# Rebalancing of the score-maximum slots over two auxiliary PSUM banks, a later slot for the second layer's denominator broadcast, and a per-tile start of the second layer's running sum

A Trainium2 kernel in raw Bass, reviewed for correctness before it was run.

## The reference

~~~python
import numpy as np
import jax
import jax.numpy as jnp
def _softmax(x, axis=-1):
    return jax.nn.softmax(x, axis=axis)
def _gelu(x):
    return jax.nn.gelu(x, approximate=True)
def _silu(x):
    return jax.nn.silu(x)
def _sigmoid(x):
    return jax.nn.sigmoid(x)
def _layernorm(x, axis=-1, eps=1e-5):
    m = jnp.mean(x, axis=axis, keepdims=True)
    v = jnp.var(x, axis=axis, keepdims=True)
    return (x - m) / jnp.sqrt(v + eps)
def _scatter_add(tgt, idx, src, axis=0):
    return tgt.at[idx].add(src)
def _segment_sum(src, seg, n):
    return jax.ops.segment_sum(src, seg, n)
kernel_name = 'mk_conv_seq_d2_conv_nchw256_95fe4f'
def setup_inputs(seed: int = 0):
    np.random.seed(seed)
    _w = jnp.asarray
    def _rec_inputs():
        import jax
        import jax.numpy as jnp
        _gk = jax.random.key(seed)
        x = -0.0002928 + 1 * jax.random.normal(jax.random.fold_in(_gk, 1), (4, 256, 64, 64), jnp.float32)
        return x
    x = _rec_inputs()
    def _L0_conv_setup():
        import jax, jax.numpy as jnp
        import numpy as np
        B, C, H, W = (4, 256, 64, 64)
        CQK = C // 8
        key = jax.random.key(seed)
        ks = jax.random.split(key, 4)
        scale = 0.02
        x = jax.random.normal(ks[0], (B, C, H, W), dtype=jnp.float32)
        Wq = jax.random.normal(ks[1], (CQK, C), dtype=jnp.float32) * scale
        bq = jnp.zeros((CQK,), dtype=jnp.float32)
        Wk = jax.random.normal(ks[2], (CQK, C), dtype=jnp.float32) * scale
        bk = jnp.zeros((CQK,), dtype=jnp.float32)
        Wv = jax.random.normal(ks[3], (C, C), dtype=jnp.float32) * scale
        bv = jnp.zeros((C,), dtype=jnp.float32)
        gamma = jnp.ones((1,), dtype=jnp.float32)
        return {'x': x, 'Wq': Wq, 'bq': bq, 'Wk': Wk, 'bk': bk, 'Wv': Wv, 'bv': bv, 'gamma': gamma}
    _L0_conv_all = _L0_conv_setup()
    _L0_conv_in = {k: v for k, v in _L0_conv_all.items() if k in ('Wq', 'bq', 'Wk', 'bk', 'Wv', 'bv', 'gamma', )}
    del _L0_conv_all
    def _L1_conv_setup():
        import jax, jax.numpy as jnp
        import numpy as np
        B, C, H, W = (8, 256, 64, 64)
        def conv1x1(x, w, b):
            return jnp.einsum('oc,nchw->nohw', w, x) + b[None, :, None, None]
        def maxpool2(x):
            return jax.lax.reduce_window(x, -jnp.inf, jax.lax.max, (1, 1, 2, 2), (1, 1, 2, 2), 'VALID')
        key = jax.random.key(seed)
        ks = jax.random.split(key, 10)
        d = C // 8
        dv = C // 2
        s = 0.05
        return {'x': jax.random.normal(ks[0], (B, C, H, W), jnp.float32), 'theta_w': jax.random.normal(ks[1], (d, C), jnp.float32) * s, 'theta_b': jax.random.normal(ks[2], (d,), jnp.float32) * s, 'phi_w': jax.random.normal(ks[3], (d, C), jnp.float32) * s, 'phi_b': jax.random.normal(ks[4], (d,), jnp.float32) * s, 'g_w': jax.random.normal(ks[5], (dv, C), jnp.float32) * s, 'g_b': jax.random.normal(ks[6], (dv,), jnp.float32) * s, 'out_w': jax.random.normal(ks[7], (C, dv), jnp.float32) * s, 'out_b': jax.random.normal(ks[8], (C,), jnp.float32) * s, 'gamma': jnp.array([0.3], jnp.float32)}
    _L1_conv_all = _L1_conv_setup()
    _L1_conv_in = {k: v for k, v in _L1_conv_all.items() if k in ('theta_w', 'theta_b', 'phi_w', 'phi_b', 'g_w', 'g_b', 'out_w', 'out_b', 'gamma', )}
    del _L1_conv_all
    return {
        "x": x,
        "L0_conv_Wq": _L0_conv_in["Wq"],
        "L0_conv_bq": _L0_conv_in["bq"],
        "L0_conv_Wk": _L0_conv_in["Wk"],
        "L0_conv_bk": _L0_conv_in["bk"],
        "L0_conv_Wv": _L0_conv_in["Wv"],
        "L0_conv_bv": _L0_conv_in["bv"],
        "L0_conv_gamma": _L0_conv_in["gamma"],
        "L1_conv_theta_w": _L1_conv_in["theta_w"],
        "L1_conv_theta_b": _L1_conv_in["theta_b"],
        "L1_conv_phi_w": _L1_conv_in["phi_w"],
        "L1_conv_phi_b": _L1_conv_in["phi_b"],
        "L1_conv_g_w": _L1_conv_in["g_w"],
        "L1_conv_g_b": _L1_conv_in["g_b"],
        "L1_conv_out_w": _L1_conv_in["out_w"],
        "L1_conv_out_b": _L1_conv_in["out_b"],
        "L1_conv_gamma": _L1_conv_in["gamma"],
    }
def reference(x, L0_conv_Wq, L0_conv_bq, L0_conv_Wk, L0_conv_bk, L0_conv_Wv, L0_conv_bv, L0_conv_gamma, L1_conv_theta_w, L1_conv_theta_b, L1_conv_phi_w, L1_conv_phi_b, L1_conv_g_w, L1_conv_g_b, L1_conv_out_w, L1_conv_out_b, L1_conv_gamma):
    import jax
    import jax.numpy as jnp
    def _L0_conv_ref(x, Wq, bq, Wk, bk, Wv, bv, gamma):
        import jax, jax.numpy as jnp
        import numpy as np
        B, C, H, W = (4, 256, 64, 64)
        CQK = C // 8
        b, c, h, w = x.shape
        n = h * w
        xf = x.reshape(b, c, n)
        q = jnp.einsum('oc,bcn->bon', Wq, xf) + bq[:, None]
        k = jnp.einsum('oc,bcn->bon', Wk, xf) + bk[:, None]
        v = jnp.einsum('oc,bcn->bon', Wv, xf) + bv[:, None]
        scores = jnp.einsum('bci,bcj->bij', q, k)
        attn = jax.nn.softmax(scores, axis=1)
        out = gamma * jnp.einsum('bcn,bnm->bcm', v, attn) + xf
        return out.reshape(b, c, h, w)
    def _L1_conv_ref(x, theta_w, theta_b, phi_w, phi_b, g_w, g_b, out_w, out_b, gamma):
        import jax, jax.numpy as jnp
        import numpy as np
        B, C, H, W = (8, 256, 64, 64)
        def conv1x1(x, w, b):
            return jnp.einsum('oc,nchw->nohw', w, x) + b[None, :, None, None]
        def maxpool2(x):
            return jax.lax.reduce_window(x, -jnp.inf, jax.lax.max, (1, 1, 2, 2), (1, 1, 2, 2), 'VALID')
        n, c, h, w = x.shape
        N, M = (h * w, h // 2 * (w // 2))
        theta = conv1x1(x, theta_w, theta_b).reshape(n, c // 8, N).transpose(0, 2, 1)
        phi = maxpool2(conv1x1(x, phi_w, phi_b)).reshape(n, c // 8, M)
        energy = jnp.einsum('nid,ndj->nij', theta, phi)
        attention = jax.nn.softmax(energy, axis=-1)
        g = maxpool2(conv1x1(x, g_w, g_b)).reshape(n, c // 2, M)
        out = jnp.einsum('ncj,nij->nci', g, attention)
        out = out.reshape(n, c // 2, h, w)
        out = conv1x1(out, out_w, out_b)
        return gamma * out + x
    def _gn(v, G=32, eps=1e-5):
        B_, C_, H_, W_ = v.shape
        g = v.reshape(B_, G, C_ // G, H_, W_)
        m = jnp.mean(g, axis=(2, 3, 4), keepdims=True)
        s = jnp.var(g, axis=(2, 3, 4), keepdims=True)
        return ((g - m) / jnp.sqrt(s + eps)).reshape(v.shape)
    def _ln_c(v, eps=1e-6):
        m = jnp.mean(v, axis=1, keepdims=True)
        s = jnp.var(v, axis=1, keepdims=True)
        return (v - m) / jnp.sqrt(s + eps)
    def _ln_t(v, eps=1e-5):
        m = jnp.mean(v, axis=-1, keepdims=True)
        s = jnp.var(v, axis=-1, keepdims=True)
        return (v - m) / jnp.sqrt(s + eps)
    def _to_tokens(v):
        B_, C_, H_, W_ = v.shape
        return v.reshape(B_, C_, H_ * W_).transpose(0, 2, 1)
    def _from_tokens(t, like):
        B_, C_, H_, W_ = like.shape
        return t.transpose(0, 2, 1).reshape(B_, C_, H_, W_)
    x = _L0_conv_ref(x, L0_conv_Wq, L0_conv_bq, L0_conv_Wk, L0_conv_bk, L0_conv_Wv, L0_conv_bv, L0_conv_gamma)
    x = _L1_conv_ref(x, L1_conv_theta_w, L1_conv_theta_b, L1_conv_phi_w, L1_conv_phi_b, L1_conv_g_w, L1_conv_g_b, L1_conv_out_w, L1_conv_out_b, L1_conv_gamma)
    return x
_drawn_inputs = setup_inputs
def setup_inputs(seed=0):
    import zlib
    import numpy as np
    out = dict(_drawn_inputs(seed))
    spreads = {'L0_conv_bq': (0.0, 0.8), 'L0_conv_bk': (0.0, 0.8), 'L0_conv_bv': (0.0, 0.1)}
    factors = {'L0_conv_Wq': 4.597,
     'L0_conv_Wk': 4.713,
     'L0_conv_Wv': 4.238,
     'L1_conv_theta_b': 8.0,
     'L1_conv_phi_b': 8.0,
     'L1_conv_g_b': 6.535,
     'L1_conv_out_b': 3.998}
    for name, (base, spread) in spreads.items():
        noise = np.random.default_rng([zlib.crc32(name.encode()), seed]).standard_normal(out[name].shape)
        drawn = base * np.exp(spread * noise) if base else spread * noise
        out[name] = jnp.asarray(drawn.astype(out[name].dtype))
    for name, factor in factors.items():
        out[name] = (out[name] * factor).astype(out[name].dtype)
    return out
~~~

## The kernel before

This version passed the check below.

Parts that the change does not touch are left out, as marked.

~~~python
from collections import namedtuple
from contextlib import ExitStack
import concourse.bass as bass
from concourse import mybir
B, C, N = 4, 256, 4096
P = 128
DK = C // 8
DV = C // 2
CT = C // P
R3 = 3 * DK
CH = 512
NCH = N // CH
SUBS = CH // P
IMG_W = 64
PW = IMG_W // 2
KT = (N // P, N // 4 // P)
KC = (N // CH, N // 4 // CH)
VT = (CT, 1)
WCOLS = 2 * P + C + DV
W_KQ, W_V, W_G = (0, P), 2 * P, 2 * P + C
COL_KQ, COL_BV, COL_BG, COL_BO, COL_G0, COL_G1 = (0, 1), 2, 4, 5, 7, 8
NCOLS = 9
PHASE = NCH * KT[0], NCH * KT[1]
IMAGE = sum(PHASE)
TILES = B * IMAGE
RING = 4
SRING = 3
AHEAD, SPLIT_AHEAD, SUM_AHEAD = 3, 2, 2
QSLOTS = 12
ASLOTS, PSLOTS = 4, 2
X0, X1, Y, S0, S1, S2, O0, A = range(8)
Job = namedtuple("Job", "name l b c k")
Entry = namedtuple("Entry", "place job")
# ... lines 34 to 45 left out
def wide(l, b, n):
    return l == 0 and n < NCH - 1
def gated(l, b):
    return l == 1 or b == 0
# ... lines 50 to 54 left out
def make_plan():
    before, during, bank = {}, {}, {}
    def on(job, at):
        bank[job] = at
        return job
    def maxima(l, b, n, kc, sub, at):
        return on(Job("ST", l, b, n, kc * SUBS + sub), at)
    def project0(b, c, banks):
        k, v0, v1 = banks
        return (on(Job("K0", 0, b, c, 0), k), Job("K0L", 0, b, c, 0),
                on(Job("V0", 0, b, c, 0), v0), Job("V0L", 0, b, c, 0),
                on(Job("V0", 0, b, c, 1), v1), Job("V0L", 0, b, c, 1))
    def rounding(l, b, c):
        return [Job("X", l, b, c, 0)] + [Job("XL", l, b, c, k) for k in range(CT)]
    def put(g, place, *jobs):
        for job in jobs:
            during.setdefault(g, []).append(Entry(place, job))
    turn = [X1, Y, S0, S1, S2]
    st_turn = [X0, O0, A]
    begin = [*rounding(0, 0, 0), *rounding(0, 0, 1)]
    for c in range(NCH):
        k, kl, v0, vl0, v1, vl1 = project0(0, c, [turn[(3 * c + i) % len(turn)] for i in range(3)])
        st = [maxima(0, 0, 0, c - 1, s, st_turn[(4 * c + s) % 3]) for s in range(SUBS)] if c else []
        begin += st[:2] + [k, v0, kl] + st[2:] + [vl0, v1, vl1]
        if c + 2 < NCH:
            begin += rounding(0, 0, c + 2)
    begin += [maxima(0, 0, 0, NCH - 1, s, (X0, O0, A, X1)[s]) for s in range(SUBS)]
    begin.append(on(Job("M", 0, 0, 0, 0), X0))
    before[0] = begin
    for b in range(B):
        more = b + 1 < B
        for n in range(NCH):
            g = tile_no(0, b, n)
            prev = chunk_before(0, b, n)
            if prev is not None:
                if wide(*prev):
                    for k in range(SUBS):
                        put(g + 1 + k, 1, Job("R", *prev, k))
                    put(g + 1 + SUBS, 1, Job("D2", *prev, 0))
                else:
                    put(g, 1, on(Job("D2", *prev, 0), X1))
                if prev[0] == 0:
                    c, h = prev[2], g + 1 + SUBS
                    put(h + 1, 1, Job("N", *prev, 0))
                    put(h + 3, 1, Job("N", *prev, 1))
                    put(h + 5, 1, Job("X", 1, b, c, 0))
                    put(h + 6, 1, Job("XL", 1, b, c, 0))
                    put(h + 8, 1, Job("XL", 1, b, c, 1))
                    put(h + 10, 1, on(Job("K1", 1, b, c, 0), X1))
                    put(h + 11, 1, Job("K1K", 1, b, c, 0), Job("K1Q", 1, b, c, 0))
                    put(h + 12, 1, Job("K1M", 1, b, c, 0), Job("K1L", 1, b, c, 0))
                    put(h + 13, 3, on(Job("G1", 1, b, c, 0), X1))
                    put(h + 15, 1, on(Job("T1", 1, b, c, 0), X1))
                    put(h + 16, 1, Job("T1L", 1, b, c, 0))
                else:
                    for k in range(CT):
                        put(g + 3 + 2 * k, 1, on(Job("Z", *prev, k), X1))
                        put(g + 3 + 1 + 2 * k, 1, Job("ZA", *prev, k))
            put(g + 22, 1, Job("XB", 0, b, n, 0))
            if n + 1 < NCH:
                steps = sorted([(t, 3 if t else 1, X0) for t in range(26) if t not in (3, 6)]
                               + [(t, 1, X1) for t in (8, 11, 14, 18 if n else 17, 22, 23, 24, 25)], key=lambda e: e[:2])
                for i, (t, place, at) in enumerate(steps):
                    put(g + t, place, maxima(0, b, n + 1, i // SUBS, i % SUBS, at))
                put(g + 27, 1, Job("M", 0, b, n + 1, 0))
            else:
                for i, (t, place, at) in enumerate([(t, 3, X0) for t in range(28)]):
                    put(g + t, place, maxima(1, b, i // SUBS, 0, i % SUBS, at))
                if more:
                    for c in range(2):
                        put(g + 20 + 5 * c, 1, Job("X", 0, b + 1, c, 0))
                        put(g + 21 + 5 * c, 1, Job("XL", 0, b + 1, c, 0))
                        put(g + 23 + 5 * c, 1, Job("XL", 0, b + 1, c, 1))
            if wide(0, b, n):
                put(g + KT[0] - SUM_AHEAD, 3, Job("PL", 0, b, n, 0))
            if wide(0, b, n):
                put(g + KT[0], 1, on(Job("D1", 0, b, n, 0), X1))
            else:
                put(g + KT[0] - 1, 2, on(Job("D1", 0, b, n, 0), X1))
        last, c = (0, b, NCH - 1), NCH - 1
        d2 = on(Job("D2", *last, 0), X0)
        k1, g1 = on(Job("K1", 1, b, c, 0), X0), on(Job("G1", 1, b, c, 0), S0)
        t1 = on(Job("T1", 1, b, c, 0), S0)
        st = [maxima(1, b, 0, 1, s, (X1, Y, S1, S2)[s]) for s in range(SUBS)]
        m0 = on(Job("M", 1, b, 0, 0), X1)
        add = [Job("N", *last, k) for k in range(CT)]
        rnd = rounding(1, b, c)
        k1k, k1q, k1m, k1l = (Job(name, 1, b, c, 0) for name in ("K1K", "K1Q", "K1M", "K1L"))
        t1l = Job("T1L", 1, b, c, 0)
        if more:
            k0, k0l, v00, v00l, v01, v01l = project0(b + 1, 0, (S1, Y, S0))
            k1_, k1_l, v10, v10l, v11, v11l = project0(b + 1, 1, (S2, X1, S1))
            k2, k2l, v20, v20l, v21, v21l = project0(b + 1, 2, (O0, Y, X1))
            before[tile_no(1, b, 0)] = [
                d2, k0, v00, *add, v01, *rnd, k0l, v00l, v01l, k1_, v10, k1_l, v10l, v11, v11l,
                k1, *rounding(0, b + 1, 2), k1k, g1, k1m, t1, *rounding(0, b + 1, 3), *st, k2, v20, m0,
                k1q, k1l, t1l, k2l, v20l]
        else:
            before[tile_no(1, b, 0)] = [d2, *add, *rnd, k1, k1k, g1, k1m, t1, *st, m0, k1q, k1l, t1l]
        for n in range(NCH):
            g = tile_no(1, b, n)
            if n:
                prev = (1, b, n - 1)
                put(g, 1, on(Job("D2", *prev, 0), X0))
                for k in range(CT):
                    put(g + 2 + 2 * k, 3, on(Job("Z", *prev, k), X0))
                    put(g + 2 + 1 + 2 * k, 3, Job("ZA", *prev, k))
                if n + 1 < NCH:
                    put(g, 1, Job("M", 1, b, n + 1, 0))
                if n in (4, 5):
                    for i in range(2):
                        put(g + 5 + i, 1, maxima(1, b, NCH - 1, 0, 2 * (n - 4) + i, X1))
            else:
                for s in range(SUBS):
                    put(g + s, 3, maxima(1, b, 1, 1, s, X0))
                put(g + 5, 1, Job("M", 1, b, 1, 0))
            put(g + KT[1] - 1, 2, on(Job("D1", 1, b, n, 0), X0))
            if n + 2 < NCH:
                for s, (t, place) in enumerate(((4, 3), (5, 3), (6, 3), (7, 3))):
                    put(g + t, place, maxima(1, b, n + 2, 1, s, Y))
            if more:
                if n < NCH - 1:
                    for s, (t, place, at) in enumerate(((2, 3, Y), (3, 3, Y), (5, 3, X0), (6, 3, X0))):
                        put(g + t, place, maxima(0, b + 1, 0, n, s, at))
                if n == NCH - 2:
                    for s in range(SUBS):
                        put(g + 4 + s, 3, maxima(0, b + 1, 0, NCH - 1, s, Y))
                if n == NCH - 1:
                    put(g, 1, Job("M", 0, b + 1, 0, 0))
        if more:
            g = tile_no(1, b, 0)
            put(g, 1, v21)
            put(g + 1, 1, v21l)
            k_at = {3: 2, 4: 8 + 3, 5: 16 + 4, 6: 32 + 1, 7: 40 + 1}
            v_at = {3: (5, 8), 4: (8 + 6, 16 + 1), 5: (24, 24 + 3),
                    6: (PHASE[1] + 8, PHASE[1] + 11), 7: (PHASE[1] + 14, PHASE[1] + 17)}
            for c in range(3, NCH):
                k, kl, v0, vl0, v1, vl1 = project0(b + 1, c, (X1, X1, X1))
                put(g + k_at[c], 3, k)
                put(g + k_at[c] + 2, 1, kl)
                put(g + v_at[c][0], 3, v0)
                put(g + v_at[c][0] + 2, 1, vl0)
                put(g + v_at[c][1], 3, v1)
                put(g + v_at[c][1] + 2, 1, vl1)
            for c, t in ((4, 4), (5, 8 + 4), (6, 16 + 5), (7, 24 + 6)):
                put(g + t, 1, Job("X", 0, b + 1, c, 0))
                put(g + t, 3, Job("XL", 0, b + 1, c, 0))
                put(g + t + 2, 1, Job("XL", 0, b + 1, c, 1))
    tail = (1, B - 1, NCH - 1)
    end = [on(Job("D2", *tail, 0), X0)]
    end += [on(Job("Z", *tail, k), (X0, X1)[k]) for k in range(CT)] + [Job("ZA", *tail, k) for k in range(CT)]
    for entries in during.values():
        entries.sort(key=lambda e: e.place)
    return before, during, end, bank
BEFORE, DURING, END, BANK = make_plan()
def job_order():
    for g in range(TILES):
        for job in BEFORE.get(g, ()):
            yield job
        for entry in DURING.get(g, ()):
            yield entry.job
    for job in END:
        yield job
USE, USES = {}, [0] * 8
ROUND, HIGH = {}, {}
LAST_READ = []
ROW_OF = {}
for _job in job_order():
# ... lines 223 to 225 left out
    if _job.name == "X":
        ROUND[_job] = len(ROUND)
        LAST_READ.append(Job("G1", 1, _job.b, _job.c, 0) if _job.l else Job("V0", 0, _job.b, _job.c, 1))
    if _job.name in ("M", "D2") and _job not in BANK and not (_job.name == "D2" and wide(*_job[1:4])):
        ROW_OF[_job] = sum(j.name == _job.name for j in ROW_OF)
    if _job.name in ("K0", "V0", "K1Q", "K1K", "T1"):
        HIGH[_job] = len(HIGH)
LAST_MAX, LAST_ON_Y, LAST_ON = {}, {}, {}
# ... lines 234 to 238 left out
for _g, _jobs in BEFORE.items():
    for _job in _jobs:
        if _job in BANK and BANK[_job] >= S0:
            LAST_ON[_g, BANK[_job]] = _job
def build(nc, x_d, w_d, wo_d, cols_d, y_d):
    f32, f32r = mybir.dt.float32, mybir.dt.float32r
    ALU, ACT, AX = mybir.AluOpType, mybir.ActivationFunctionType, mybir.AxisListType
# ... lines 246 to 248 left out
    spill_v = nc.dram_tensor("spill", [B, C, N], f32, kind="Internal").ap().rearrange("b (t p) n -> p (b t) n", p=P)
    ctx = ExitStack()
    with ctx:
        def sb(name, shape, dt=f32):
            return ctx.enter_context(nc.sbuf_tensor(name, shape, dt))
        def pb(name):
            return ctx.enter_context(nc.psum_tensor(name, [P, CH], f32))
        def sem(name):
            return ctx.enter_context(nc.semaphore(name))
# ... lines 258 to 262 left out
        vl = (sb("vl0", [P, KT[0], C], f32r), sb("vl1", [P, KT[1], DV], f32r))
        prob = sb("prob", [P, RING, CH])
        prob_h = sb("prob_h", [P, RING, CH], f32r)
        prob_l = sb("prob_l", [P, RING, CH], f32r)
        xh = [sb(f"xh{i}", [P, CT, CH], f32r) for i in range(2)]
        xl = [sb(f"xl{i}", [P, CT, CH], f32r) for i in range(2)]
        w_sb = prob[:, :, :].rearrange("p i c -> p (i c)")[:, 0:CT * WCOLS].rearrange("p (t m) -> p t m", t=CT)
        wh = sb("wh", [P, CT, WCOLS], f32r)
        wl = sb("wl", [P, CT, WCOLS], f32r)
# ... lines 272 to 290 left out
        o_ps = [pb(f"o_ps{i}") for i in range(2)]
        acc = pb("acc")
        aux = (pb("aux0"), pb("aux1"), o_ps[1], *s_ps, o_ps[0], acc)
        w_in, cols_in = sem("w_in"), sem("cols_in")
        xa_in = [sem(f"xa_in{i}") for i in range(ASLOTS)]
# ... lines 296 to 299 left out
        s_full, p_ready, ph_ready, pl_ready = sem("s_full"), sem("p_ready"), sem("ph_ready"), sem("pl_ready")
        av_done, acc_done = sem("av_done"), sem("acc_done")
        full = [sem(f"full{i}") for i in range(len(aux))]
        free = [sem(f"free{i}") for i in range(len(aux))]
# ... lines 304 to 332 left out
        def wait_scaled(eng, l, b, c):
            wait_free(eng, Job("D1" if wide(l, b, c) else "D2", l, b, c, 0))
        KQ_K, KQ_Q, NM = slice(0, 2 * DK), slice(2 * DK, R3), slice(R3, R3 + 2)
        Q_PAD = slice(2 * DK, P)
# ... lines 337 to 339 left out
        def _(sp):
# ... lines 341 to 364 left out
            def entry(job):
                name, l, b, c, k = job
                row = chunk_no(l, b, c)
                if name in ("N", "ZA") and k == CT - 1:
                    store_a(l, b, c)
                elif name == "XL" and l == 1 and k == CT - 1:
                    reload(0, b, c)
                elif name == "M" and job in ROW_OF:
                    i = ROW_OF[job]
                    sp.wait_ge(nm_turn, i + 1)
# ... lines 375 to 380 left out
            with nc.allow_non_contiguous_dma(reason="rows of one value per partition"):
                for g in range(TILES):
# ... lines 383 to 386 left out
                    for e in DURING.get(g, ()):
                        entry(e.job)
                        if e.job.name == "ZA" and e.job.k == CT - 1:
                            late.setdefault(g + 2, []).append(e.job)
                for job in END:
# ... lines 392 to 395 left out
        def _(pool):
# ... lines 397 to 404 left out
            def split_prob(h):
                i = h % RING
                pool.wait_ge(ph_ready, h + 1)
                wait(pool, av_done, h - RING + 1)
                nc.gpsimd.tensor_tensor(out=prob_l[:, i, :], in0=prob[:, i, :], in1=prob_h[:, i, :].bitcast(f32),
                                        op=ALU.subtract).then_inc(pl_ready, 1)
            def entry(job):
                name, l, b, c, k = job
                if name == "XL":
# ... lines 414 to 416 left out
                    nc.gpsimd.tensor_tensor(out=xl[r % 2][:, k, :], in0=src[:, k, :],
                                            in1=xh[r % 2][:, k, :].bitcast(f32),
                                            op=ALU.subtract).then_inc(xl_ready, 1)
                elif name == "N":
                    slot, _ = a_slot(0, b, c)
                    pool.wait_ge(xb_ready, CT * image0(b, c) + CT)
# ... lines 423 to 426 left out
                    nc.gpsimd.tensor_tensor(out=xa[slot][:, k, :], in0=osb[:, k, :], in1=xa[slot][:, k, :],
                                            op=ALU.add).then_inc(x1_ready, 1)
                elif name == "ZA":
                    slot, turn = a_slot(1, b, c)
                    pool.wait_ge(xa_in[slot], 16 * (turn + 1))
# ... lines 432 to 444 left out
        def _(act):
# ... lines 446 to 456 left out
            def exps(h):
                i, s = h % RING, h % SRING
                act.wait_ge(s_full, h + 1)
                wait(act, pl_ready, h - RING + 1)
                wait(act, acc_done, h - RING + 1)
                nc.scalar.activation(prob[:, i, :], s_ps[s][:, :], ACT.Exp).then_inc(p_ready, 1)
                wait(act, av_done, h - RING + 1)
                nc.scalar.activation(prob_h[:, i, :], s_ps[s][:, :], ACT.Exp).then_inc(ph_ready, 1)
            def copy_o(l, b, n):
                act.wait_ge(av_done, tile_no(l, b, n, KT[l] - 1) + 1)
                prev = chunk_before(l, b, n)
                if prev is not None:
                    if prev[0] == 0:
                        act.wait_ge(x1_ready, CT * image0(*prev[1:]) + CT)
# ... lines 471 to 473 left out
            def copy_acc(l, b, n):
                prev = chunk_before(l, b, n)
                if prev is not None:
                    wait_full(act, Job("D1", *prev, 0))
                act.wait_ge(acc_done, tile_no(l, b, n, KT[l] - 1) + 1)
                if not wide(l, b, n):
                    wait(act, y_ready, CT * (image0(b, n) - 1) + 1 if l and n else CT * NCH * b)
                nc.scalar.activation(psums[:, :] if wide(l, b, n) else zc[:, 0, :], acc[:, :],
                                     ACT.Copy).then_inc(psums_ready, 1)
            def biased(l, dst, src, rows):
                return nc.scalar.activation(dst, src, ACT.Identity, bias=cols[rows, COL_KQ[l]:COL_KQ[l] + 1])
            def entry(job):
                name, l, b, c, k = job
                bank = aux[BANK[job]] if job in BANK else None
                if name == "X":
# ... lines 489 to 497 left out
                    nc.scalar.activation(xh[r % 2][:, :, :], src[:, :, :], ACT.Copy).then_inc(xh_ready, 1)
                elif name == "XB":
                    slot, turn = a_slot(0, b, c)
                    act.wait_ge(xa_in[slot], 16 * (turn + 1))
                    if image0(b, c) < ASLOTS:
                        act.wait_ge(xl_ready, CT * ROUND[Job("X", 0, 0, c, 0)] + CT)
                    for ct in range(CT):
                        nc.scalar.activation(xa[slot][:, ct, :], xa[slot][:, ct, :], ACT.Identity,
                                             bias=gbv[:, ct:ct + 1]).then_inc(xb_ready, 1)
                elif name in ("K0", "K1Q"):
                    q = queries[:, q_slot(l, b, c), :]
                    if l:
# ... lines 510 to 515 left out
                    biased(l, q[0:DK, :], bank[KQ_Q, :], KQ_Q).then_inc(high_ready, 1)
                elif name == "K1K":
                    act.wait_ge(ppool_ready, image0(b, c) + 1)
                    biased(1, keys[1][KQ_K, c * P:(c + 1) * P], ppool[:, :], KQ_K).then_inc(high_ready, 1)
                elif name == "V0":
                    wait_full(act, job)
                    at = c * SUBS + 2 * k
                    nc.scalar.activation(vh[0][:, at:at + 2, :], bank[:, :].rearrange("p (t m) -> p t m", t=2),
                                         ACT.Copy).then_inc(high_ready, 1)
                    p = image0(b, c) + PSLOTS
                    if k == 1 and ASLOTS + PSLOTS <= p < B * NCH:
                        load_p(p)
                elif name == "T1":
                    wait_full(act, job)
                    nc.scalar.activation(vh[1][:, c, :], bank[:, 0:P], ACT.Copy).then_inc(high_ready, 1)
                elif name == "Z":
                    j = image0(b, c)
                    wait(act, y_ready, CT * (j - 1) + k + 1)
                    wait_full(act, Job("D1", 1, b, c, 0))
                    wait_full(act, job)
                    nc.scalar.activation(zc[:, k, :], bank[:, :], ACT.Identity, bias=cb[:, k:k + 1],
                                         scale=cols[:, COL_G1:COL_G1 + 1]).then_inc(free[BANK[job]], 1)
            act.wait_ge(act_setup, 2)
            act.wait_ge(dve_setup, 4)
            for g in range(TILES):
                l, b, n, t = tile_at(g)
                if t == 0 and g:
                    copy_o(*chunk_before(l, b, n))
                for job in BEFORE.get(g, ()):
                    entry(job)
                if t == KT[l] - SUM_AHEAD:
                    copy_acc(l, b, n)
                for h in begun_at(g, AHEAD):
                    exps(h)
                for e in DURING.get(g, ()):
                    entry(e.job)
            copy_o(1, B - 1, NCH - 1)
            for job in END:
                entry(job)
        @block.vector
        def _(dve):
            nc.vector.memset(keys[0][R3:P, :].bitcast(f32), 1.0)
            nc.vector.memset(keys[1][R3:P, :].bitcast(f32), 1.0)
            dve.wait_ge(w_in, 16)
            nc.vector.tensor_copy(wh[:, :, :], w_sb).then_inc(dve_setup, 1)
            dve.wait_ge(dve_setup, 1)
            nc.vector.tensor_tensor(out=wl[:, :, :], in0=w_sb, in1=wh[:, :, :].bitcast(f32),
                                    op=ALU.subtract).then_inc(dve_setup, 1)
            dve.wait_ge(cols_in, 32)
            dve.wait_ge(pool_setup, 2)
            nc.vector.tensor_copy(ident_r[:, :], ident[:, :])
            dve.wait_ge(pe_setup, 1)
            nc.vector.tensor_tensor(out=cb[:, :], in0=cols[:, COL_BO:COL_BO + CT], in1=aux[X0][:, 0:CT],
                                    op=ALU.add).then_inc(dve_setup, 1)
            dve.wait_ge(dve_setup, 3)
            nc.vector.tensor_scalar(cb[:, :], cb[:, :], cols[:, COL_G1:COL_G1 + 1], None,
                                    ALU.mult).then_inc(dve_setup, 1)
            def add_prob(h):
                l, b, n, t = tile_at(h)
                i = h % RING
                dve.wait_ge(p_ready, h + 1)
                if t == 0:
                    wait(dve, psums_ready, chunk_no(l, b, n))
                    prev = chunk_before(l, b, n)
                    if prev is not None and wide(*prev):
                        dve.wait_ge(low_sums, prev[1] * (NCH - 1) + prev[2] + 1)
                    if (h, A) in LAST_ON:
                        wait_free(dve, LAST_ON[h, A])
                elif t == 1:
                    nc.vector.tensor_tensor(out=acc[:, :], in0=prob[:, (h - 1) % RING, :], in1=prob[:, i, :],
                                            op=ALU.add).then_inc(acc_done, 2)
                else:
                    dve.wait_ge(acc_done, h)
                    nc.vector.tensor_tensor(out=acc[:, :], in0=prob[:, i, :], in1=acc[:, :],
                                            op=ALU.add).then_inc(acc_done, 1)
            def copy_o(b, n):
                dve.wait_ge(av_done, tile_no(0, b, n, KT[0] - 1) + 1)
                prev = chunk_before(0, b, n)
                if prev is not None:
                    if prev[0] == 0:
                        dve.wait_ge(x1_ready, CT * image0(*prev[1:]) + CT)
                    else:
                        wait_full(dve, Job("Z", *prev, CT - 1))
                nc.vector.tensor_copy(osb[:, 1, :], o_ps[1][:, :]).then_inc(o_dve, 1)
            def low(dst, src, scalar, hi):
                if scalar is None:
                    return nc.vector.tensor_tensor(out=dst, in0=src, in1=hi.bitcast(f32), op=ALU.subtract)
                return nc.vector.scalar_tensor_tensor(out=dst, in0=src, scalar=scalar, in1=hi.bitcast(f32),
                                                      op0=ALU.add, op1=ALU.subtract)
            def pool_max(dst, src):
                return nc.vector.tensor_reduce(
                    out=dst.rearrange("p (h w) -> p h w", w=PW),
                    in_=src.rearrange("p (h a w b) -> p h w a b", a=2, b=2, w=PW), axis=AX.XY, op=ALU.max)
            chained = [0]
            def chain(ins):
                ins.then_inc(mx_chain, 1)
                chained[0] += 1
                dve.wait_ge(mx_chain, chained[0])
            def maximum(job):
                _, l, b, n, k = job
                bank = aux[BANK[job]]
                kc, sub = divmod(k, SUBS)
                dst = mx1[:, n, sub, kc:kc + 1] if l else mx0[:, sub, kc:kc + 1]
                wait_full(dve, job)
                ins = nc.vector.tensor_reduce(out=dst, in_=bank[:, :], axis=AX.X, op=ALU.max)
                if LAST_MAX[l, b, n] != job:
                    ins.then_inc(free[BANK[job]], 1)
                    return
                chain(ins)
                nm = bank[:, 0:SUBS]
                chain(nc.vector.tensor_reduce(out=nm, in_=mx1[:, n, :, :] if l else mx0[:, :, :], axis=AX.X,
                                              op=ALU.max, negate=True))
                rows = Job("M", l, b, n, 0)
                if rows in BANK:
                    hi, lo = nm_wide[:, :, R3], nm_wide[:, :, R3 + 1]
                else:
                    hi, lo = nm_cols[:, 0:SUBS], nm_cols[:, SUBS:2 * SUBS]
                chain(nc.vector.tensor_copy(hi, nm))
                nc.vector.tensor_tensor(out=lo, in0=nm, in1=hi.bitcast(f32), op=ALU.subtract).then_inc(free[BANK[job]], 1)
                if rows not in BANK:
                    dve.wait_ge(free[BANK[job]], USE[job] + 1)
                    wait(dve, nm_in, 16 * SUBS * ROW_OF[rows])
                    nc.vector.transpose(out=nm_turned[:, :], in_=nm_cols[:, :].bitcast(f32)).then_inc(nm_turn, 1)
            def entry(job):
                name, l, b, c, k = job
                bank = aux[BANK[job]] if job in BANK else None
                if name == "ST":
                    maximum(job)
                elif name == "M" and job in BANK:
                    wait_full(dve, job)
                    nc.vector.tensor_copy(queries[NM, q_slot(l, b, c), :], bank[NM, :]).then_inc(
                        free[BANK[job]], 1)
                elif name == "PL":
                    dve.wait_ge(psums_ready, chunk_no(l, b, c) + 1)
                    nc.vector.tensor_tensor(out=psums_l[:, :], in0=acc[:, :], in1=psums[:, :].bitcast(f32),
                                            op=ALU.subtract).then_inc(low_sums, 1)
                elif name == "D1" and not wide(l, b, c):
                    wait_full(dve, job)
                    nc.vector.reciprocal(rsum[:, :], bank[:, 0:SUBS]).then_inc(free[BANK[job]], 1)
                elif name == "R":
                    sums = Job("D1", l, b, c, 0)
                    bank = aux[BANK[sums]]
                    wait_full(dve, sums)
                    at = slice(k * P, (k + 1) * P)
                    nc.vector.reciprocal(bank[:, at], bank[:, at]).then_inc(inverted, 1)
                elif name == "D2":
                    if job in BANK:
                        wait_full(dve, job)
# ... lines 664 to 670 left out
                    if l == 0:
                        for ct in range(CT):
                            if ct == 1:
                                dve.wait_ge(o_dve, image0(b, c) + 1)
                            nc.vector.scalar_tensor_tensor(
                                out=osb[:, ct, :], in0=osb[:, ct, :], scalar=cols[:, COL_G0:COL_G0 + 1],
                                in1=recip[:, :], op0=ALU.mult, op1=ALU.mult).then_inc(
                                    normed if ct == 0 else done, 1)
                    else:
                        if prev[0] == 0:
                            dve.wait_ge(x1_ready, CT * image0(*prev[1:]) + CT)
                        else:
                            wait_full(dve, Job("Z", *prev, CT - 1))
                        nc.vector.tensor_tensor(out=osb[:, 1, :], in0=osb[:, 0, :], in1=recip[:, :],
                                                op=ALU.mult).then_inc(done, 1)
                elif name == "G1":
                    wait_full(dve, job)
                    prev = image0(b, c) - 1
                    if prev >= 0:
                        wait_full(dve, Job("T1", 1, prev // NCH, prev % NCH, 0))
                    pool_max(gpool[:, :], bank[:, :]).then_inc(free[BANK[job]], 1)
                elif name == "K1":
                    wait_full(dve, job)
                    prev = image0(b, c) - 1
# ... lines 695 to 697 left out
                    pool_max(ppool[:, :], bank[KQ_K, :]).then_inc(ppool_ready, 1)
                elif name == "K1M":
                    at = slice(c * P, (c + 1) * P)
                    dve.wait_ge(high_ready, HIGH[Job("K1K", 1, b, c, 0)] + 1)
                    dve.wait_ge(ppool_ready, image0(b, c) + 1)
                    low(keys[1][LK, at], ppool[K1, :], cols[K1, COL_KQ[1]:COL_KQ[1] + 1],
                        keys[1][K1, at]).then_inc(key1_ready, 1)
                elif name in ("K0L", "K1L"):
                    src_job = Job(name[:2], l, b, c, 0)
                    bank = aux[BANK[src_job]]
# ... lines 708 to 714 left out
                    low(q[LQ, :], bank[KQ_Q, :], cols[KQ_Q, COL_KQ[l]:COL_KQ[l] + 1],
                        q[KQ_Q, :]).then_inc(free[BANK[src_job]], 1)
                elif name == "V0L":
                    src_job = Job("V0", 0, b, c, k)
                    at = c * SUBS + 2 * k
                    dve.wait_ge(high_ready, HIGH[src_job] + 1)
                    low(vl[0][:, at:at + 2, :], aux[BANK[src_job]][:, :].rearrange("p (t m) -> p t m", t=2), None,
                        vh[0][:, at:at + 2, :]).then_inc(free[BANK[src_job]], 1)
                elif name == "T1L":
                    src_job = Job("T1", 1, b, c, 0)
                    dve.wait_ge(high_ready, HIGH[src_job] + 1)
                    low(vl[1][:, c, :], aux[BANK[src_job]][:, 0:P], None,
                        vh[1][:, c, :]).then_inc(free[BANK[src_job]], 1)
            for g in range(TILES):
                l, b, n, t = tile_at(g)
                prev = chunk_before(l, b, n)
                if t == 0 and prev is not None and prev[0] == 0:
                    copy_o(*prev[1:])
                for job in BEFORE.get(g, ()):
                    entry(job)
                fresh = t == KT[l] - SUM_AHEAD
                if not fresh:
                    for h in begun_at(g, SUM_AHEAD):
                        add_prob(h)
# ... lines 739 to 746 left out
        def _(pe):
            mm = nc.tensor.matmul
            pe.wait_ge(cols_in, 32)
            for ct in range(CT):
                last = mm(aux[X0][:, ct:ct + 1], wo[:, ct * P:(ct + 1) * P], cols[:, COL_BG:COL_BG + 1],
                          start=True, stop=True)
            last.then_inc(pe_setup, 1)
# ... lines 754 to 769 left out
            def attend(h, ct):
                l, b, n, t = tile_at(h)
                if ct == 0:
                    if t == 0:
                        prev = chunk_before(l, b, n)
                        if prev is not None:
                            pe.wait_ge(o_act, chunk_no(l, b, n))
                            if prev[0] == 0:
                                pe.wait_ge(o_dve, image0(*prev[1:]) + 1)
                        if n == 0 and l == 0:
                            wait_free(pe, LAST_ON_Y[b])
                        if (h, O0) in LAST_ON:
# ... lines 782 to 804 left out
            def entry(job):
                if job not in BANK:
                    return
                name, l, b, c, k = job
                at, dst = BANK[job], aux[BANK[job]]
                wait(pe, free[at], USE[job])
                if at == Y and l == 1 or at == Y and b > 0:
                    pe.wait_ge(o_dve, image0(b if l else b - 1, NCH - 1) + 1)
                if at == O0 and b > 0:
                    pe.wait_ge(o_act, chunk_no(0, b - 1, NCH - 1) + 1)
                if name == "ST":
# ... lines 816 to 821 left out
                    last = mm(dst[:, :], queries[:, q_slot(l, b, c), sub * P:(sub + 1) * P],
                              keys[l][:, chunk(kc)], start=True, stop=True)
                elif name == "M":
                    wait_free(pe, LAST_MAX[l, b, c])
                    for s in range(SUBS):
                        last = mm(dst[0:R3 + 2, s * P:(s + 1) * P], nm_wide[:, s, :], ident_r[:, :], start=True, stop=True)
                elif name == "D1":
                    pe.wait_ge(psums_ready, chunk_no(l, b, c) + 1)
                    if wide(l, b, c):
# ... lines 831 to 833 left out
                    for s in range(0 if wide(l, b, c) else SUBS):
                        last = mm(dst[:, s:s + 1], zc[:, 0, s * P:(s + 1) * P], ones[:, 0:1], start=True, stop=True)
                elif name == "D2":
                    wait_free(pe, Job("D1", l, b, c, 0))
                    for s in range(SUBS):
                        last = mm(dst[:, s * P:(s + 1) * P], rsum[:, s:s + 1].broadcast_to([P, P]), ident[:, :],
                                  start=True, stop=True)
                elif name == "Z":
                    wait_scaled(pe, l, b, c)
                    last = mm(dst[:, :], wo[:, k * P:(k + 1) * P], osb[:, 1, :], start=True, stop=True)
                elif name in ("K0", "K1"):
                    last = conv(dst[:, :], W_KQ[l], P, ROUND[Job("X", l, b, c, 0)])
                elif name == "G1":
                    last = conv(dst[:, :], W_G, DV, ROUND[Job("X", 1, b, c, 0)])
                elif name == "T1":
                    wait_free(pe, Job("G1", 1, b, c, 0))
                    last = nc.tensor.transpose(dst[:, 0:P], gpool[:, :], ident[:, :])
                elif name == "V0":
                    r = ROUND[Job("X", 0, b, c, 0)]
                    pe.wait_ge(xl_ready, CT * r + CT)
# ... lines 854 to 865 left out
            for g in range(TILES):
# ... lines 867 to 875 left out
                for h in begun_at(g, AHEAD):
                    if not (fresh and h == g + SRING):
                        scores(h)
                entries_at(1)
# ... lines 880 to 888 left out
def kernel(x, L0_conv_Wq, L0_conv_bq, L0_conv_Wk, L0_conv_bk, L0_conv_Wv, L0_conv_bv, L0_conv_gamma,
# ... lines 890 to 917 left out
    ins = [nc.dram_tensor(k, a.shape, f32, kind="ExternalInput").ap() for k, a in arrays.items()]
    y = nc.dram_tensor("y", (B, C, N), f32, kind="ExternalOutput").ap()
# ... lines 920 to 923 left out
~~~

## The change

The change smooths the load on the tensor and vector engines. In layer 0 it moves one of the 32 score-maximum jobs per chunk from bank X0 to X1 and respaces the X1 jobs over the quiet part of the chunk, so that the last maximum falls at place 1 of tile 25 instead of place 3. In layer 1 the D2 broadcast is issued later in its tile, behind the attention work. The layer 1 row sum now starts with a copy of the first probability tile into `acc`, so that each tile releases its `prob` slot by itself instead of the first two being added together.

~~~diff
--- before.py
+++ after.py
@@ -111,10 +111,10 @@
                         put(g + 3 + 2 * k, 1, on(Job("Z", *prev, k), X1))
                         put(g + 3 + 1 + 2 * k, 1, Job("ZA", *prev, k))
             put(g + 22, 1, Job("XB", 0, b, n, 0))
             if n + 1 < NCH:
-                steps = sorted([(t, 3 if t else 1, X0) for t in range(26) if t not in (3, 6)]
-                               + [(t, 1, X1) for t in (8, 11, 14, 18 if n else 17, 22, 23, 24, 25)], key=lambda e: e[:2])
+                steps = sorted([(t, 3 if t else 1, X0) for t in range(25) if t not in (3, 6)]
+                               + [(t, 1, X1) for t in (8, 9, 11, 13, 14, 22, 23, 24, 25)], key=lambda e: e[:2])
                 for i, (t, place, at) in enumerate(steps):
                     put(g + t, place, maxima(0, b, n + 1, i // SUBS, i % SUBS, at))
                 put(g + 27, 1, Job("M", 0, b, n + 1, 0))
             else:
@@ -154,9 +154,9 @@
         for n in range(NCH):
             g = tile_no(1, b, n)
             if n:
                 prev = (1, b, n - 1)
-                put(g, 1, on(Job("D2", *prev, 0), X0))
+                put(g, 3, on(Job("D2", *prev, 0), X0))
                 for k in range(CT):
                     put(g + 2 + 2 * k, 3, on(Job("Z", *prev, k), X0))
                     put(g + 2 + 1 + 2 * k, 3, Job("ZA", *prev, k))
                 if n + 1 < NCH:
@@ -580,9 +580,11 @@
                     if prev is not None and wide(*prev):
                         dve.wait_ge(low_sums, prev[1] * (NCH - 1) + prev[2] + 1)
                     if (h, A) in LAST_ON:
                         wait_free(dve, LAST_ON[h, A])
-                elif t == 1:
+                    if l:
+                        nc.vector.tensor_copy(acc[:, :], prob[:, i, :]).then_inc(acc_done, 1)
+                elif t == 1 and l == 0:
                     nc.vector.tensor_tensor(out=acc[:, :], in0=prob[:, (h - 1) % RING, :], in1=prob[:, i, :],
                                             op=ALU.add).then_inc(acc_done, 2)
                 else:
                     dve.wait_ge(acc_done, h)
~~~

## The check

The check is the build for the chip, then a run in the instruction-level simulator with its race detector on. The run must end, and the outputs must be finite and agree with the reference within bounds. The ways it can end:

A. it passes
B. a data race: two accesses to the same memory (SBUF, PSUM or DRAM) that nothing orders, a PSUM bank conflict among them
C. a semaphore race: a wait that different increments can meet, or an increment or clear that is not ordered with a wait and can change what the wait sees
D. deadlock or hang: instructions wait on each other for ever, whether the build finds the cycle, the simulator stops, or the run times out
E. NaN or inf turns up in an output or on the way
F. wrong values: finite, but they differ from the reference by more than the check allows
G. a read of memory that was never written or still holds another tile's data, or an access out of bounds
H. the build refuses the kernel: no space, an operand or instruction that the hardware rules do not allow, or a check of the builder such as low-precision accumulation
I. the chip stops the program with an error

## The review, before the run

**Running sum in `acc`.** For `l == 1`, the t = 0 copy adds 1 to `acc_done`. Tile t = 1 then takes the `else` branch, waits `acc_done >= h` and adds 1. Layer 0 still adds 2 at t = 1. From t = 1 on, and in layer 1 already from t = 0, the count after tile h is h + 1, which matches `exps` (`h - RING + 1`) and `copy_acc` (last tile + 1).

- The new first write to `acc` sits behind `wait(dve, psums_ready, chunk_no(l, b, n))`, so ACT's read of the previous sum is finished. That wait already stood at t = 0, so no new dependency appears.
- `prob[:, i, :]` is read behind `p_ready`. The t = 1 add no longer reads slot h - 1, so the earlier release is right.
- An fp32 VectorE write to PSUM is legal. Bank A is used by ST only in `before[0]`. Safe.

**D2 at place 3.** The previous D1 is on X0 at tile g - 1, place 2, and the next X0 job is Z at g + 2. No X0 job lies between places 1 and 3 of tile g, so bank order is unchanged.
- The attention work of tile g needs `exps(g)` and `o_act`, and neither depends on D2.
- DVE runs its running-sum work before it waits for D2. Safe.

**Count of maxima.** `range(25)` without 3 and 6 gives 23 jobs on X0. Nine on X1 make 32, so every (kc, sub) pair is covered. The last job is now (25, 1, X1). `maximum` takes its bank from `BANK[job]`, and the next X1 use is D1 at tile 32. Safe.

**X1 when the previous chunk is in layer 0.** D1, R and D2 are finished by tile 5. K1 is at 15, G1 at (18, 3), T1 at 20 and T1L at 21. ST at 8, 9, 11, 13, 14 and 22–25 fits between them.

**X1 for n = 0 with b > 0.** This place deserves the least trust. The projection of the next image spills into that chunk:

`6: (PHASE[1] + 8, PHASE[1] + 11), 7: (PHASE[1] + 14, PHASE[1] + 17)`

The base is `tile_no(1, b, 0)` and `PHASE[1]` is 64, so these are tiles 8, 11, 14 and 17 of layer 0, image b + 1, chunk 0. Each V0 goes on X1 at place 3. Its V0L comes two tiles later at place 1, that is at 10, 13, 16 and 19.

V0 has one release of X1: V0L's `.then_inc(free[BANK[src_job]], 1)` on DVE. ACT's V0 copy only raises `high_ready`.

The old ST tiles 8, 11, 14 and 17 fitted exactly: each came after a V0L and before the next V0. The old `18 if n else 17` existed for this chunk. The new list has (9, 1, X1):

- Tile 8, place 1: ST on X1, use u.
- Tile 8, place 3: V0 (c = 6, k = 0) on X1, use u + 1.
- Tile 9, place 1: ST on X1, use u + 2. PE runs `wait(pe, free[at], USE[job])` and needs V0's release.
- DVE at tile 9: `maximum` runs `wait_full(dve, job)` for that same ST.
- DVE at tile 10: V0L, which would release X1, stands behind that wait.

PE waits for V0L, and V0L waits in program order behind an ST that PE has not issued. The Trainium skill's PSUM page says the VectorE queue is strictly FIFO, and the code walks `DURING` tile by tile, so nothing can overtake. First occurrence: image 1, global tile 320 + 9 = 329. Image 0 has no spilled V0 and gets through.

The other new slots hold. At tile 13 the V0L was put in the earlier loop trip over b, so the stable sort keeps it ahead of the ST. At tile 14 the ST comes before V0 at place 3.

**Races and numerics before that point.** Every X1 reuse is gated by `full` and `free`. Sums keep their tile order, with a copy in place of the first paired add, so values do not change.

A 2%, B 1%, C 1%, D 93%, E 0.5%, F 1%, G 0.5%, H 0.5%, I 0.5%

Forecast: D

## The result

The version deadlocked.

~~~text
DeadlockException: Deadlock detected!
simulate(): machine quiescent with 7 timeline(s) still parked — deadlock:
  core 0 I-16535: parked on SemWait { wait: SyncWait { sync_type: semaphore, id: 123, ant_name: Some("full1"), wait_mode: sem_ge_imm, wait_value: Some(123), wait_reg: None }, receive_overhead_ns: 7 }
  core 0 I-16537: parked on DeviceAcquire { device: Engine { engine: DVE, component: WAIT_STAGE }, role: OTHER, parts: DeviceParts { mask: 65535, mode: 0 } }
  core 0 I-16539: parked on DeviceAcquire { device: Engine { engine: DVE, component: WAIT_STAGE }, role: OTHER, parts: DeviceParts { mask: 65535, mode: 0 } }
  core 0 I-1836: parked on SemWait { wait: SyncWait { sync_type: semaphore, id: 118, ant_name: Some("ph_ready"), wait_mode: sem_ge_imm, wait_value: Some(334), wait_reg: None }, receive_overhead_ns: 8 }
  core 0 I-206: parked on SemWait { wait: SyncWait { sync_type: semaphore, id: 149, ant_name: Some("nm_turn"), wait_mode: sem_ge_imm, wait_value: Some(16), wait_reg: None }, receive_overhead_ns: 0 }
  core 0 I-28265: parked on SemWait { wait: SyncWait { sync_type: semaphore, id: 131, ant_name: Some("free1"), wait_mode: sem_ge_imm, wait_value: Some(122), wait_reg: None }, receive_overhead_ns: 12 }
  core 0 I-7571: parked on SemWait { wait: SyncWait { sync_type: semaphore, id: 116, ant_name: Some("s_full"), wait_mode: sem_ge_imm, wait_value: Some(334), wait_reg: None }, receive_overhead_ns: 4 }
  Core 0: ACT waits for PE, PE waits for ACT.
  Core 0: ACT is stuck at I-7571 (EventSemaphore, just before kernel.py:462): s_full (Sem116) is 333 and must be >= 334. PE I-28281 (Matmult, kernel.py:768) would add 1, but comes 11 instructions after I-28265, where PE is stuck; 946 more instructions would add to it.
  Core 0: PE is stuck at I-28265 (EventSemaphore, just before kernel.py:824): free1 (Sem131) is 121 and must be >= 122. ACT I-9815 (Activation, kernel.py:536) would add 1, but comes 1162 instructions after I-7571, where ACT is stuck; 337 more instructions would add to it.
  Core 0: PL is stuck at I-1836 (EventSemaphore, just before kernel.py:409): ph_ready (Sem118) is 333 and must be >= 334. ACT I-7574 (Activation, kernel.py:464) would add 1, but comes 2 instructions after I-7571, where ACT is stuck; 946 more instructions would add to it.
  Core 0: SP is stuck at I-206 (DMACopy, kernel.py:377): nm_turn (Sem149) is 15 and must be >= 16. DVE I-16646 (StreamTranspose, kernel.py:640) would add 1, but comes 64 instructions after I-16535, where DVE is stuck; 43 more instructions would add to it.
[cut]
~~~

## The repair

A later version passed the same check. Against the failing version:

~~~diff
--- before.py
+++ after.py
@@ -106,20 +106,20 @@
                     put(h + 13, 3, on(Job("G1", 1, b, c, 0), X1))
                     put(h + 15, 1, on(Job("T1", 1, b, c, 0), X1))
                     put(h + 16, 1, Job("T1L", 1, b, c, 0))
                 else:
                     for k in range(CT):
                         put(g + 3 + 2 * k, 1, on(Job("Z", *prev, k), X1))
                         put(g + 3 + 1 + 2 * k, 1, Job("ZA", *prev, k))
             put(g + 22, 1, Job("XB", 0, b, n, 0))
             if n + 1 < NCH:
-                steps = sorted([(t, 3 if t else 1, X0) for t in range(25) if t not in (3, 6)]
-                               + [(t, 1, X1) for t in (8, 9, 11, 13, 14, 22, 23, 24, 25)], key=lambda e: e[:2])
+                steps = sorted([(t, 3 if t else 1, X0) for t in range(25) if n == 0 or t not in (3, 6)]
+                               + [(t, 1, X1) for t in ((8, 9, 11, 13, 14) if n else (8, 11, 14)) + (22, 23, 24, 25)], key=lambda e: e[:2])
                 for i, (t, place, at) in enumerate(steps):
                     put(g + t, place, maxima(0, b, n + 1, i // SUBS, i % SUBS, at))
                 put(g + 27, 1, Job("M", 0, b, n + 1, 0))
             else:
                 for i, (t, place, at) in enumerate([(t, 3, X0) for t in range(28)]):
                     put(g + t, place, maxima(1, b, i // SUBS, 0, i % SUBS, at))
                 if more:
                     for c in range(2):
                         put(g + 20 + 5 * c, 1, Job("X", 0, b + 1, c, 0))
@@ -149,19 +149,19 @@
                 d2, k0, v00, *add, v01, *rnd, k0l, v00l, v01l, k1_, v10, k1_l, v10l, v11, v11l,
                 k1, *rounding(0, b + 1, 2), k1k, g1, k1m, t1, *rounding(0, b + 1, 3), *st, k2, v20, m0,
                 k1q, k1l, t1l, k2l, v20l]
         else:
             before[tile_no(1, b, 0)] = [d2, *add, *rnd, k1, k1k, g1, k1m, t1, *st, m0, k1q, k1l, t1l]
         for n in range(NCH):
             g = tile_no(1, b, n)
             if n:
                 prev = (1, b, n - 1)
-                put(g, 3, on(Job("D2", *prev, 0), X0))
+                put(g, 1, on(Job("D2", *prev, 0), X0))
                 for k in range(CT):
                     put(g + 2 + 2 * k, 3, on(Job("Z", *prev, k), X0))
                     put(g + 2 + 1 + 2 * k, 3, Job("ZA", *prev, k))
                 if n + 1 < NCH:
                     put(g, 1, Job("M", 1, b, n + 1, 0))
                 if n in (4, 5):
                     for i in range(2):
                         put(g + 5 + i, 1, maxima(1, b, NCH - 1, 0, 2 * (n - 4) + i, X1))
             else:
~~~

## Which parts matter

Each of these was run through the same check:

- only the part of the repair at lines 115 to 116 (from `steps = sorted([(t, 3 if t else 1, X0) for t in range(25) if t not in `) of the failing version: passed the check
- only the part of the repair at lines 158 to 158 (from `put(g, 3, on(Job("D2", *prev, 0), X0))`) of the failing version: deadlocked, as before

## Why

The failing line is the X1 list `(t, 1, X1) for t in (8, 9, 11, 13, 14, 22, 23, 24, 25)`, used for chunks 0 to 6 of layer 0. In chunk 0 of images 1 to 3, X1 also carries value projections left over from the previous image: `6: (PHASE[1] + 8, PHASE[1] + 11), 7: (PHASE[1] + 14, PHASE[1] + 17)`. These V0 jobs land at tiles 8, 11, 14 and 17 of that chunk, at place 3. Each is released by its V0L, on VectorE, two tiles later at place 1.

The new ST at tile 9 falls between a V0 and its V0L. In code order:

- PE, tile 8: ST on X1 (place 1), then V0 on X1 (place 3).
- PE, tile 9: ST on X1, behind `wait(pe, free[at], USE[job])`.
- VectorE, tile 9: the same ST, behind `wait_full(dve, job)`.
- VectorE, tile 10: V0L, whose `.then_inc(free[BANK[src_job]], 1)` would release V0's use.

PE needs the increment from V0L. VectorE reaches V0L only after the ST, and PE has not issued that ST.

The numbers agree with the message. Count the X1 jobs from zero:

| Jobs on X1 | Uses | Total |
|---|---|---|
| `before[0]` | 6 | 6 |
| Image 0, layer 0, chunk 0 | 10 | 16 |
| Chunks 1–6, 13 each | 78 | 94 |
| Chunk 7 | 4 | 98 |
| Image 0, layer 1, with projections inside it | 19 | 117 |

Image 1, chunk 0 then uses X1 for D2 (117), two Z (118, 119), ST at tile 8 (120), V0 (121) and ST at tile 9 (122). The last waits for `free1` to reach 122 on PE and `full1` to reach 123 on VectorE, which are the parked values. `free1` is 121 because V0 is unreleased.

SP supplies a second check. Image 0 holds fourteen M jobs outside `BANK` (seven per layer) and the one for image 1's chunk 0 makes fifteen. The sixteenth belongs to image 1's chunk 1, and `nm_turn` stands at 15 with 16 wanted.

The tool's summary, "ACT waits for PE, PE waits for ACT", shows a consequence. ACT waits for scores that PE issues later. The `Activation` it offers for `free1` is 1162 instructions further on in ACT. The increment due next by the code is V0L's on VectorE; the printed log is cut and does not name it.

The repair at lines 115 to 116 removes the fault. For `n == 0` the X1 tiles become 8, 11, 14 and 22–25, so each early ST comes before a V0 in its tile and after the preceding V0L. The two lost slots return on X0 at tiles 3 and 6: 25 + 7 = 32 jobs, as before. The cyclic order is gone, so this is a cure. That part alone passed.

Moving D2 back to place 1 has nothing to do with it: alone it deadlocked as before, and the passing part left D2 at place 3. The `acc` change is in both versions and is not the cause.

By the code, tile 13 does no harm, because V0L was appended to that tile first and the sort is stable. Moving tile 9 alone is not run.

## On a chip

The same program would hang on a chip: the missing increment lies behind a wait in VectorE's own stream, and no timing can supply it. The Trainium skill's "Debugging Trainium Hangs" names unsatisfiable semaphore waits as a cause of kernel hangs; this version was not run on a chip.

## The review in hindsight

The review was right in letter, place and mechanism. The deciding step was to place the spilled projections from the layer 1 schedule onto the tiles of the next image's chunk 0, and to see that the old ST tiles "fitted exactly: each came after a V0L and before the next V0". It then compared the PE order and the VectorE order of the same bank at tiles 8, 9 and 10.

It worked with a symbolic use number u. Counting X1 from the start gives u = 120, and the waits it described become the reported 122 and 123. It cleared D2 at place 3 and the `acc` copy, and the separate run of the repair's first part supports both, since that version kept them and passed. Its finding on tile 13 rests on append order and has no run of its own.

## What to carry to other kernels

When a static schedule moves a job on a shared PSUM bank, list every user of that bank over the same tiles, including jobs that another loop spills into them by a large offset. Between a producer's slot and the slot of the entry that releases its bank, place no other job on that bank whose consumer runs on the releasing engine ahead of the release. Check the first chunk of a later image separately, since the first image may lack the spilled jobs. Count the bank's uses: where each use adds one to each semaphore, a wait at k on `free` before the issue and one at k + 1 on `full` before the read belong to the use numbered k from zero.
